# Router score turn-back in the MoE tail: one full 128×128 transpose per block in place of two pairs of 16-row transposes, with a new score-bank layout and semaphore counts

A Trainium2 kernel in raw Bass, reviewed for correctness before it was run.

## The reference

~~~python
import numpy as np
import jax
import jax.numpy as jnp
def _softmax(x, axis=-1):
    return jax.nn.softmax(x, axis=axis)
def _gelu(x):
    return jax.nn.gelu(x, approximate=True)
def _silu(x):
    return jax.nn.silu(x)
def _sigmoid(x):
    return jax.nn.sigmoid(x)
def _layernorm(x, axis=-1, eps=1e-05):
    m = jnp.mean(x, axis=axis, keepdims=True)
    v = jnp.var(x, axis=axis, keepdims=True)
    return (x - m) / jnp.sqrt(v + eps)
def _scatter_add(tgt, idx, src, axis=0):
    return tgt.at[idx].add(src)
def _segment_sum(src, seg, n):
    return jax.ops.segment_sum(src, seg, n)
kernel_name = 'mk_seq_preln_d1_jaxref_r2_7b48f2'
def setup_inputs(seed: int=0):
    np.random.seed(seed)
    _w = jnp.asarray
    def _L0_attn_setup():
        import jax, jax.numpy as jnp
        import numpy as np
        D_MODEL = 512
        D_STATE = 128
        key = jax.random.key(seed)
        ks = jax.random.split(key, 16)
        dm, ds = (D_MODEL, D_STATE)
        def lin(kw, kb, out_f, in_f):
            bound = 1.0 / np.sqrt(in_f)
            W = jax.random.uniform(kw, (out_f, in_f), jnp.float32, -bound, bound)
            b = jax.random.uniform(kb, (out_f,), jnp.float32, -bound, bound)
            return (W, b)
        x = jax.random.normal(ks[0], (8, 1024, dm), jnp.float32)
        A = jax.random.normal(ks[1], (ds, ds), jnp.float32) * 0.05
        B_w, B_b = lin(ks[2], ks[3], ds, dm)
        C_w, C_b = lin(ks[4], ks[5], dm, ds)
        D_w, D_b = lin(ks[6], ks[7], dm, dm)
        s_w1, s_b1 = lin(ks[8], ks[9], dm // 2, dm)
        s_w2, s_b2 = lin(ks[10], ks[11], ds, dm // 2)
        g_w, g_b = lin(ks[12], ks[13], dm, dm)
        return {'x': x, 'A': A, 'B_w': B_w, 'B_b': B_b, 'C_w': C_w, 'C_b': C_b, 'D_w': D_w, 'D_b': D_b, 's_w1': s_w1, 's_b1': s_b1, 's_w2': s_w2, 's_b2': s_b2, 'g_w': g_w, 'g_b': g_b}
    _L0_attn_in = _L0_attn_setup()
    def _L0_ffn_setup():
        import jax, jax.numpy as jnp
        import numpy as np
        B, S, H, E = (2, 4096, 512, 8)
        SCALE = 0.5
        key = jax.random.key(seed)
        k1, k2 = jax.random.split(key)
        x = jax.random.normal(k1, (B, S, H), dtype=jnp.float32)
        gate_w = jax.random.normal(k2, (E, H), dtype=jnp.float32) * 0.02
        coeff = SCALE * (1.0 + 0.05 * jnp.arange(E, dtype=jnp.float32))
        expert_w = coeff[:, None, None] * jnp.eye(H, dtype=jnp.float32)
        return {'x': x, 'gate_w': gate_w, 'expert_w': expert_w}
    _L0_ffn_in = _L0_ffn_setup()
    _d = {'L0_attn_x': _L0_attn_in['x'], 'L0_attn_A': _L0_attn_in['A'], 'L0_attn_B_w': _L0_attn_in['B_w'], 'L0_attn_B_b': _L0_attn_in['B_b'], 'L0_attn_C_w': _L0_attn_in['C_w'], 'L0_attn_C_b': _L0_attn_in['C_b'], 'L0_attn_D_w': _L0_attn_in['D_w'], 'L0_attn_D_b': _L0_attn_in['D_b'], 'L0_attn_s_w1': _L0_attn_in['s_w1'], 'L0_attn_s_b1': _L0_attn_in['s_b1'], 'L0_attn_s_w2': _L0_attn_in['s_w2'], 'L0_attn_s_b2': _L0_attn_in['s_b2'], 'L0_attn_g_w': _L0_attn_in['g_w'], 'L0_attn_g_b': _L0_attn_in['g_b'], 'L0_ffn_gate_w': _L0_ffn_in['gate_w'], 'L0_ffn_expert_w': _L0_ffn_in['expert_w']}
    _x0 = _d['L0_attn_x']
    _d['L0_attn_x'] = jax.random.normal(jax.random.fold_in(jax.random.key(seed), 1), (2, 4096, 512), dtype=_x0.dtype)
    del _x0
    return _d
def reference(L0_attn_x, L0_attn_A, L0_attn_B_w, L0_attn_B_b, L0_attn_C_w, L0_attn_C_b, L0_attn_D_w, L0_attn_D_b, L0_attn_s_w1, L0_attn_s_b1, L0_attn_s_w2, L0_attn_s_b2, L0_attn_g_w, L0_attn_g_b, L0_ffn_gate_w, L0_ffn_expert_w):
    def _L0_attn_ref(x, A, B_w, B_b, C_w, C_b, D_w, D_b, s_w1, s_b1, s_w2, s_b2, g_w, g_b):
        import jax, jax.numpy as jnp
        import numpy as np
        D_MODEL = 512
        D_STATE = 128
        s = jax.nn.sigmoid(jax.nn.silu(jnp.einsum('btd,hd->bth', x, s_w1) + s_b1) @ s_w2.T + s_b2)
        Bt = jnp.einsum('btd,sd->bts', x, B_w) + B_b
        u = Bt * s
        h0 = jnp.zeros((x.shape[0], A.shape[0]), x.dtype)
        def step(h, u_t):
            h = h @ A.T + u_t
            return (h, h)
        _, hs = jax.lax.scan(step, h0, jnp.swapaxes(u, 0, 1))
        hs = jnp.swapaxes(hs, 0, 1)
        y = jnp.einsum('bts,ds->btd', hs, C_w) + C_b + jnp.einsum('btd,ed->bte', x, D_w) + D_b
        gate = jax.nn.sigmoid(jnp.einsum('btd,ed->bte', x, g_w) + g_b)
        return y * gate
    def _L0_ffn_ref(x, gate_w, expert_w):
        import jax, jax.numpy as jnp
        import numpy as np
        B, S, H, E = (2, 4096, 512, 8)
        SCALE = 0.5
        scores = jnp.einsum('bsh,eh->bse', x, gate_w)
        chosen = jnp.argmax(scores, axis=-1)
        onehot = jax.nn.one_hot(chosen, gate_w.shape[0], dtype=x.dtype)
        expert_out = jnp.einsum('bsh,efh->bsef', x, expert_w)
        return x + jnp.einsum('bsef,bse->bsf', expert_out, onehot)
    x = L0_attn_x
    x = x + _L0_attn_ref(_layernorm(x, axis=-1), L0_attn_A, L0_attn_B_w, L0_attn_B_b, L0_attn_C_w, L0_attn_C_b, L0_attn_D_w, L0_attn_D_b, L0_attn_s_w1, L0_attn_s_b1, L0_attn_s_w2, L0_attn_s_b2, L0_attn_g_w, L0_attn_g_b)
    x = x + _L0_ffn_ref(_layernorm(x, axis=-1), L0_ffn_gate_w, L0_ffn_expert_w)
    return x
_drawn_inputs = setup_inputs
def setup_inputs(seed=0):
    import zlib
    import numpy as np
    out = dict(_drawn_inputs(seed))
    spreads = {}
    factors = {'L0_attn_B_b': 8.0,
     'L0_attn_D_b': 4.368,
     'L0_attn_s_w1': 6.165,
     'L0_attn_s_b1': 46.174,
     'L0_attn_s_w2': 6.0,
     'L0_attn_s_b2': 64.0,
     'L0_attn_g_b': 8.0}
    for name, (base, spread) in spreads.items():
        noise = np.random.default_rng([zlib.crc32(name.encode()), seed]).standard_normal(out[name].shape)
        drawn = base * np.exp(spread * noise) if base else spread * noise
        out[name] = jnp.asarray(drawn.astype(out[name].dtype))
    for name, factor in factors.items():
        out[name] = (out[name] * factor).astype(out[name].dtype)
    return out
~~~

## The kernel before

This version passed the check below.

Parts that the change does not touch are left out, as marked.

~~~python
import concourse.bass as bass
from concourse import mybir
from contextlib import ExitStack
def preln_ssm_moe_kernel(nc, x, A, B_w, B_b, C_w, C_b, D_w, D_b, s_w1, s_b1, s_w2, s_b2, g_w, g_b,
                         gate_w, expert_w, out):
    f32, f32r, bf16 = mybir.dt.float32, mybir.dt.float32r, mybir.dt.bfloat16
    i32, u16 = mybir.dt.int32, mybir.dt.uint16
    ALU, ACT, AX = mybir.AluOpType, mybir.ActivationFunctionType, mybir.AxisListType
    P = 128
    NB, S, D = x.shape
    NS = A.shape[0]
    DH = s_w1.shape[0]
    E = expert_w.shape[0]
    KD, KH = D // P, DH // P
    EPS = 1e-5
    TB = 512
    SB = TB // NB
    NT = TB // P
    NBLK = NB * S // TB
    LASTB = NBLK - 1
    J = 2
    PAIRS = SB // J
    CW = PAIRS * NB
    CH = PAIRS // 2
    CHUNK = 2 * J
    LEVELS = [2 ** i for i in range((CH - 1).bit_length())]
    NSTEP = 3 + len(LEVELS) + 1
    POWERS = [1, J] + [CHUNK * o for o in LEVELS]
    RW = D + 4
    SHIFT, RSTD, TID = D, D + 1, D + 2
    REG = NB * S + P
    DUMMY = E * REG
    SLOTS = NB * S // P + E - 1
    OOB = NB * S
    RING = 3
    M, R = 2 * NT, NT
    FULL = SLOTS // M
    LOOSE = 3
    EARLY = ((NBLK - 2) * TB // P - (E - 1)) // M
    FIRST = EARLY * M
    TABLE = max(FIRST, SLOTS - FIRST)
    AT_ONCE = 3
    MIXED = LOOSE * M
    SC_RANK, SC_COUNT, SC_TURN = 2 * NT * E, 3 * NT * E, 2 * P
    x_t = [x[n].rearrange("(b t p) d -> b p t d", t=SB // P, p=P) for n in range(NB)]
    out_rows = out.rearrange("n s d -> (n s) d")
    turned_w = nc.dram_tensor("turned_experts", (E, P, 2 * KD * D), f32, kind="Internal").ap()
    routed = nc.dram_tensor("routed_rows", (DUMMY + P, RW), f32, kind="Internal").ap()
    def wait(eng, sem, value):
        if not isinstance(value, int) or value > 0:
            eng.wait_ge(sem, value)
    with ExitStack() as keep:
        def psum(name):
            return keep.enter_context(nc.psum_tensor(name, [P, 512], f32))
        def sem(name):
            return keep.enter_context(nc.semaphore(name))
        def kb(name, shape, dt=f32):
            return keep.enter_context(nc.sbuf_tensor(name, shape, dt))
        Y = [psum(f"y{i}") for i in range(NT)]
        G, TP, SA, SC = psum("gates"), psum("turned"), psum("scan"), psum("scores")
        XT_BANKS = [SA, TP, G, SC]
        raw = kb("raw_weights", [P, RING, KD, D])
        ident = kb("ident", [P, P])
        tri, ones = kb("strictly_before", [P, P], bf16), kb("ones", [P, P], bf16)
        run = kb("list_ends", [P, E])
        e_iota = kb("expert_iota", [P, NT, E])
        end_rows = kb("list_end_rows", [1, E], i32)
        padrow = kb("padrow", [P, RW])
        gate = kb("gate", [P, NT, D])
        x_rows_odd = kb("x1_rows1", [P, NT, RW])
        x2T = kb("x1T_hi", [P, KD, 2 * P], f32r), kb("x1T_lo", [P, KD, 2 * P], f32r)
        scT = kb("scoresT", [2 * E, 2 * P])
        gateT = kb("gateT", [P, KD, 2, E], f32r)
        endp = kb("chunk_ends", [P, CH, 2, NB], f32r)
        carried = kb("carried_state", [P, NB])
        st1, st2 = kb("ln1_stats", [P, NT, 6]), kb("ln2_stats", [P, NT, 6])
        mv1, mv2 = kb("ln1_mean_var", [P, NT, 2]), kb("ln2_mean_var", [P, NT, 2])
        neg1, shift1 = kb("ln1_minus_mean", [P, NT]), kb("ln1_shift", [P, NT])
        gstat, gmean = kb("gate_w_stats", [E, 6]), kb("gate_w_mean", [E, 2])
        ve1, ve2 = kb("ln1_var_eps", [P, NT]), kb("ln2_var_eps", [P, NT])
        rs1, mhalf = kb("ln1_rstd", [P, NT]), kb("minus_half", [P, NT])
        negm2 = kb("ln2_minus_mean", [P, NT])
        scores = kb("score_sums", [P, NT, E])
        top, best = kb("top_score", [P, NT]), kb("best", [P, NT])
        hit, cand = kb("is_top", [P, NT, E]), kb("candidate", [P, NT, E])
        onehot = kb("onehot", [P, NT + 1, E], bf16)
        pos, picked = kb("list_position", [P, NT, E]), kb("picked_position", [P, NT, E])
        dest = [kb(f"dest{q}", [P, NT], i32) for q in range(2)]
        ids = [kb(f"ids{r}", [P, 1], i32) for r in range(R)]
        count, tiles_f, cum, gap = kb("list_count", [1, E]), kb("list_tiles", [1, E]), kb("tiles_upto", [1, E]), kb("list_gap", [1, E])
        tiles_i, tiles_s, zeros = kb("list_tiles_i", [1, E], i32), kb("list_tiles_s", [1, E], i32), kb("zeros_row", [1, E])
        taken = kb("tiles_taken", [1, E + 1])
        upto, before, shift = kb("taken_upto", [1, E]), kb("taken_before", [1, E]), kb("taken_shift", [1, E])
        slot_iota = kb("slot_iota", [1, TABLE])
# ... lines 95 to 103 left out
        with ExitStack() as main:
            def sb(name, shape, dt=f32):
                return main.enter_context(nc.sbuf_tensor(name, shape, dt))
            def pair(name, shape):
                return sb(name + "_hi", shape, f32r), sb(name + "_lo", shape, f32r)
            xrow = [sb("x1_rows0", [P, NT, RW]), x_rows_odd]
# ... lines 110 to 125 left out
        with ExitStack() as later:
            def at(name, shape, dt=f32r):
                return later.enter_context(nc.sbuf_tensor(name, shape, dt))
# ... lines 129 to 136 left out
        S_ = {}
# ... lines 138 to 159 left out
        out_sent = [sem(f"out_sent{r}") for r in range(R)]
        def counted_waits(eng, *waits):
            waits = [(sem, v if isinstance(v, int) else eng.to_reg(v)) for sem, v in waits]
            eng.wait_ge(S_["ident_made"], 1)
# ... lines 164 to 178 left out
        JOBS = []
# ... lines 180 to 193 left out
        RAW_NEED = [32, 16, 16]
        PREP_BANKS, POW_BANK = Y[:NT - 1], Y[NT - 1]
        JOB_LOAD = ([(S_["s1_loaded"], 16)] * KD + [(raw_loaded[0], RAW_NEED[0])] * 2
# ... lines 197 to 201 left out
        PK = [1] + [2 ** i for i in range(1, POWERS[-1].bit_length() - 1)]
# ... lines 203 to 208 left out
        ROUNDS = [[("T", 1, 0, 0)], [("T", 2, 1, 1), ("P", 2, 1, 1)],
# ... lines 210 to 212 left out
        COPIED = [sum(len(done) for done in ROUNDS[:n]) for n in range(len(ROUNDS) + 1)]
        STAGES = [[("pow", 0), ("pow", 1), ("pow", 2), ("job", 0), ("pow", 3), ("job", 1), ("job", 2), ("pow", 4)]
# ... lines 215 to 233 left out
        x1_joined = [yb[:, j, :] for j in range(2)]
        def score_bank(b):
            return Y[NT // 2] if b == LASTB else SC
        odd_rnorm = raw_flat[:, M * RW + 2 * D:M * RW + 3 * D]
# ... lines 238 to 252 left out
        def _(sp):
# ... lines 254 to 380 left out
            def flip_odd(m, turn):
                n, q, nq = odd(m, turn)
                counted_waits(sp, (S_["odd_halves"], n + 1), (S_["odd_joined"], n - 1))
                sp.dma_start_transpose(odd_flipped[q], odd_halves[q]).then_inc(odd_flip[q], 16)
            def load_two(s, m, turn):
# ... lines 386 to 403 left out
            sp.wait_ge(S_["row_table"], 2)
            with sp.Fori(EARLY, FULL) as u:
                for m in range(0, M, 2):
                    load_two(u * M + m, m, u)
            for s in range(FULL * M, SLOTS - 1, 2):
                load_two(s, s % M, FULL)
            load_slot(SLOTS - 1, (SLOTS - 1) % M)
            for d in (SLOTS - 4, SLOTS - 2):
                flip_odd(d % M, d // M)
        @block.gpsimd
        def _(pool):
            made = [nc.gpsimd.memset(mhalf[:], -0.5), nc.gpsimd.memset(ident[:], 0.0),
                    nc.gpsimd.memset(tri[:], 1.0), nc.gpsimd.memset(ones[:], 1.0),
                    nc.gpsimd.memset(padrow[:], 0.0),
                    nc.gpsimd.memset(xrow[0][:, :, D:RW], 0.0), nc.gpsimd.memset(xrow[1][:, :, D:RW], 0.0),
                    nc.gpsimd.memset(zeros[:], 0.0), nc.gpsimd.memset(onehot[:, NT, :], 0.0), nc.gpsimd.memset(taken[:], 0.0)]
            for ins in made:
                ins.then_inc(S_["consts_made"], 1)
            pool.wait_ge(S_["consts_made"], len(made))
            nc.gpsimd.affine_select(out=ident[:], in_=ident[:], compare_op=ALU.not_equal, fill=1.0, base=0,
                                    pattern=[[-1, P]], channel_multiplier=1).then_inc(S_["ident_made"], 1)
            nc.gpsimd.affine_select(out=tri[:], in_=tri[:], compare_op=ALU.is_gt, fill=0.0, base=0,
                                    pattern=[[1, P]], channel_multiplier=-1).then_inc(S_["consts2_made"], 1)
            for tile, pattern, mult in ((run[:], [[REG, E]], 0), (e_iota[:], [[0, NT], [1, E]], 0),
                                        (slot_iota[:], [[1, TABLE]], 0)):
                nc.gpsimd.iota(tile, pattern=pattern, base=0, channel_multiplier=mult,
                               allow_small_or_imprecise_dtypes=True).then_inc(S_["consts2_made"], 1)
            nc.gpsimd.memset(padrow[:].bitcast(i32)[:, TID:TID + 1], OOB).then_inc(S_["pad_made"], 1)
            for q in range(2):
                nc.gpsimd.iota(xrow[q][:].bitcast(i32)[:, :, TID].rearrange("p (n t) -> p n t", n=NB),
                               pattern=[[S, NB], [P, SB // P]], base=(q - 2) * SB,
                               channel_multiplier=1).then_inc(S_["ids_ready"], 1)
            def rstd1(b):
                counted_waits(pool, (S_["mv1_ready"], b + 1))
                nc.gpsimd.tensor_scalar(ve1[:], mv1[:, :, 1], EPS, None, ALU.add).then_inc(S_["ve1_ready"], 1)
                pool.wait_ge(S_["ve1_ready"], b + 1)
                wait(pool, S_["xn_ready"], NT * b)
                nc.gpsimd.tensor_tensor(rs1[:], ve1[:], mhalf[:], ALU.pow).then_inc(S_["rstd1_ready"], 1)
                counted_waits(pool, (S_["shift1_ready"], b))
                nc.gpsimd.tensor_scalar(neg1[:], mv1[:, :, 0], -1.0, None, ALU.mult).then_inc(S_["neg1_ready"], 1)
                counted_waits(pool, (S_["neg1_ready"], b + 1), (S_["rstd1_ready"], b + 1))
                nc.gpsimd.tensor_tensor(shift1[:], neg1[:], rs1[:], ALU.mult).then_inc(S_["shift1_ready"], 1)
            def residual(b, q):
                pool.wait_ge(xres_loaded[q], 16 * NB * (b // 2 + 1))
                for i in range(NT):
                    pool.wait_ge(S_["gate_ready"], NT * b + i + 1)
                    pool.wait_ge(S_["yb_ready"], NT * b + i + 1)
                    for part in (slice(0, D // 2), slice(D // 2, D)):
                        ins = nc.gpsimd.tensor_tensor(yb[:, i, part], yb[:, i, part], gate[:, i, part], ALU.mult)
                    ins.then_inc(S_["gated"], 1)
                    pool.wait_ge(S_["gated"], NT * b + i + 1)
                    for part in (slice(0, D // 2), slice(D // 2, D)):
                        ins = nc.gpsimd.tensor_tensor(xrow[q][:, i, part], xrow[q][:, i, part], yb[:, i, part], ALU.add)
                    ins.then_inc(S_["x1_ready"], 1)
            def rstd2(b, q):
                row_i = xrow[q][:].bitcast(i32)[:, :, TID]
                counted_waits(pool, (S_["mv2_ready"], b + 1))
                nc.gpsimd.tensor_scalar(ve2[:], mv2[:, :, 1], EPS, None, ALU.add).then_inc(S_["ve2_ready"], 1)
                pool.wait_ge(S_["ve2_ready"], b + 1)
                nc.gpsimd.tensor_tensor(xrow[q][:, :, RSTD], ve2[:], mhalf[:], ALU.pow).then_inc(S_["rstd2_ready"], 1)
                counted_waits(pool, (S_["shift_ready"], b))
                nc.gpsimd.tensor_scalar(negm2[:], mv2[:, :, 0], -1.0, None, ALU.mult).then_inc(S_["negm2_ready"], 1)
                counted_waits(pool, (S_["rstd2_ready"], b + 1), (S_["negm2_ready"], b + 1))
                nc.gpsimd.tensor_tensor(xrow[q][:, :, SHIFT], negm2[:], xrow[q][:, :, RSTD], ALU.mult
                                        ).then_inc(S_["shift_ready"], 1)
                counted_waits(pool, (S_["ids_ready"], b + 2))
                nc.gpsimd.tensor_scalar(row_i, row_i, float(2 * SB), None, ALU.add).then_inc(S_["ids_ready"], 1)
            def scatter(b, q, tiles=range(NT)):
                counted_waits(pool, (S_["dest_ready"], b + 1), (S_["shift_ready"], b + 1),
                              (S_["ids_ready"], b + 3))
                for i in tiles:
# ... lines 475 to 477 left out
            def add_identity(b, j):
                f = expert_piece(b, j)[1]
                pool.wait_ge(w_loaded[j], 16 * (b + 1))
                part = w_raw[j][:, f * P:(f + 1) * P]
                nc.gpsimd.tensor_tensor(part, part, ident[:], ALU.add).then_inc(w_ident[j], 1)
            def body(b, q):
                if b > 0:
# ... lines 485 to 498 left out
            def slot_rows_of(s, m, turn):
                r, rturn = kept(s, m, turn)
                counted_waits(pool, (row_loaded[m], 16 * (turn + 1)), (out_sent[r], 16 * rturn))
                nc.gpsimd.tensor_copy(ids[r][:], rows[m].bitcast(i32)[:, TID:TID + 1]).then_inc(S_["slot_ids"], 1)
            def slot_store(s, r):
                counted_waits(pool, (S_["slot_result"], s + 1), (S_["slot_ids"], s + 1))
                nc.gpsimd.indirect_dma_start(
                    out=out_rows, out_offset=bass.IndirectOffsetOnAxis(ap=ids[r][:, 0:1], axis=0),
# ... lines 507 to 527 left out
        def _(act):
# ... lines 529 to 531 left out
            def prep(stage):
                for what, n in STAGES[stage]:
                    if what == "pow":
                        act.wait_ge(S_["pow_psum"], n + 1)
                        for i, (side, k, _, _) in enumerate(ROUNDS[n]):
                            nc.scalar.activation(tslot(k) if side == "T" else pslot(k),
                                                 POW_BANK[:, i * NS:(i + 1) * NS], ACT.Copy
                                                 ).then_inc(S_["pow_copied"], 1)
                    else:
                        act.wait_ge(S_["w_turned"], n + 1)
                        nc.scalar.activation(JOBS[n][2][0], job_view(n), ACT.Copy).then_inc(S_["w_hi"], 1)
            def powers_hi():
                act.wait_ge(S_["pow_copied"], COPIED[-1])
                nc.scalar.activation(AT[0][:].rearrange("p k s -> p (k s)"), powT[:, 0:len(POWERS) * NS],
                                     ACT.Copy).then_inc(S_["pow_hi"], 1)
            prep(0)
            act.wait_ge(S_["cols_loaded"], 16 * (KH + 2))
            def tail_hi(b, i):
# ... lines 550 to 552 left out
                else:
                    act.wait_ge(S_["x2T_psum"], x1_on_pe(b, i))
                    src = by_block(turn_bank(b, i))
                nc.scalar.activation(turned_rows(b, i)[0][:, :, i % 2 * P:(i % 2 + 1) * P], src, ACT.Copy
                                     ).then_inc(S_["x2T_hi"], 1)
            def halve_x1(b, i):
                act.wait_ge(S_["x1_ready"], NT * b + i + 1)
                nc.scalar.activation(x1_halves[i - 2].rearrange("p (h d) -> p h d", h=2), planes(xrow[b % 2][:, i, 0:D]), ACT.Copy
                                     ).then_inc(S_["x1_halves"], 1)
            def join_x1(b, i):
                act.wait_ge(x1_turned[i - 2], 16 * b)
                nc.scalar.activation(planes(x1_joined[i - 2]), x1_flipped[i - 2].rearrange("p (h k) t -> p h (k t)", h=2), ACT.Copy
                                     ).then_inc(S_["x1_joined"], 1)
            def scoresT(b, pair):
                act.wait_ge(S_["scoresT_psum"], 2 * b + pair + 1)
                nc.scalar.activation(scT[:], score_bank(b)[0:2 * E, SC_TURN:], ACT.Copy).then_inc(S_["scoresT_ready"], 1)
            def gates(b, i):
                act.wait_ge(S_["g_sum"], NT * b + i + 1)
                nc.scalar.activation(gate[:, i, :], gate[:, i, :], ACT.Sigmoid).then_inc(S_["gate_ready"], 1)
            def normalise1(b, i):
                act.wait_ge(S_["shift1_ready"], b + 1)
                nc.scalar.activation(xin[:, i, :], xin[:, i, :], ACT.Identity, bias=shift1[:, i:i + 1],
                                     scale=rs1[:, i:i + 1]).then_inc(S_["xn_ready"], 1)
            def halve(b, i):
                normalise1(b, i)
                n = turn_of(b, i)
                act.wait_ge(S_["xn_ready"], NT * b + i + 1)
                wait(act, x_turned[n % 2], 16 * (n // 2))
                nc.scalar.activation(halves[n % 2][:].rearrange("p (h d) -> p h d", h=2), planes(xin[:, i, :]), ACT.Copy
                                     ).then_inc(S_["x_halves"], 1)
            def halve_piece(b, j):
                act.wait_ge(w_ident[j], b + 1)
                wait(act, w_flip[j], 16 * b)
                nc.scalar.activation(w_halves[j].rearrange("p (h d) -> p h d", h=2), planes(w_raw[j]), ACT.Copy
                                     ).then_inc(w_halved[j], 1)
            def join_piece(b, j):
                act.wait_ge(w_flip[j], 16 * (b + 1))
                wait(act, w_low[j], b)
                nc.scalar.activation(planes(w_whole[j].rearrange("p k t -> p (k t)")),
                                     w_flipped[j].rearrange("p (h k) t -> p h (k t)", h=2), ACT.Copy
                                     ).then_inc(w_joined[j], 1)
                act.wait_ge(w_joined[j], b + 1)
                wait(act, w_sent[j], 16 * b)
                nc.scalar.activation(w_parts[j][:, 0], w_whole[j], ACT.Copy).then_inc(w_high[j], 1)
            def join(b, i):
                n = turn_of(b, i)
# ... lines 599 to 601 left out
                nc.scalar.activation(planes(joined[n % 2][:].rearrange("p k t -> p (k t)")),
                                     flipped[n % 2][:].rearrange("p (h k) t -> p h (k t)", h=2), ACT.Copy
                                     ).then_inc(S_["joined"], 1)
            def high(b, i):
                act.wait_ge(S_["joined"], turn_of(b, i) + 1)
                act.wait_ge(S_["g_psum"], NT * (b - 1) + i + 1)
                nc.scalar.activation(xT[0][:, :, i * P:(i + 1) * P], joined[turn_of(b, i) % 2][:], ACT.Copy
                                     ).then_inc(S_["xT_hi"], 1)
            def body(b):
# ... lines 611 to 623 left out
                for m in range(KH):
# ... lines 625 to 632 left out
                    act.wait_ge(S_["silu_ready"], KH * b + m + 1)
                    nc.scalar.activation(sT[0][:, m, :], (TP, G)[m][:], ACT.Copy).then_inc(S_["silu_hi"], 1)
                if b == 1:
                    join_piece(0, 0)
# ... lines 637 to 694 left out
                act.wait_ge(S_["h_sum"], b + 1)
                nc.scalar.activation(hT[0][:, :, 0, :], first_of, ACT.Copy).then_inc(S_["h_hi"], 1)
                if ahead:
                    if dma:
# ... lines 699 to 706 left out
            def slot_hi(s, m, turn):
                act.wait_ge(S_["slot_turned"], on_pe(s, m, turn))
                wait(act, S_["slot_psum"], s - 1)
                bank = (TP, SC)[m % 2]
                nc.scalar.activation(x2T[0][:, :, m % 2 * P:(m % 2 + 1) * P], by_block(bank), ACT.Copy).then_inc(S_["slot_hi"], 1)
            def slot_norm(s, m, turn):
                act.wait_ge(row_loaded[m], 16 * (turn + 1))
# ... lines 714 to 770 left out
        def _(dve):
# ... lines 772 to 777 left out
            def ln1_mv(b):
                counted_waits(dve, (S_["stats1"], NT * (b + 1)), (S_["rstd1_ready"], b), (S_["neg1_ready"], b))
                for i in range(NT):
                    ins = nc.vector.bn_aggr(mv1[:, i, :], st1[:, i, :])
# ... lines 782 to 849 left out
            def ln2_stats(b, q, i):
                dve.wait_ge(S_["x1_ready"], NT * b + i + 1)
                nc.vector.bn_stats(st2[:, i, :], xrow[q][:, i, 0:D]).then_inc(S_["stats2"], 1)
            def ln2_mv(b):
                counted_waits(dve, (S_["stats2"], NT * (b + 1)), (S_["rstd2_ready"], b), (S_["negm2_ready"], b))
                for i in range(NT):
                    ins = nc.vector.bn_aggr(mv2[:, i, :], st2[:, i, :])
                ins.then_inc(S_["mv2_ready"], 1)
            def tail_lo(b, i):
                dve.wait_ge(S_["x2T_hi"], NT * b + i + 1)
                hi, lo = [h[:, :, i % 2 * P:(i % 2 + 1) * P] for h in turned_rows(b, i)]
                src = x1_joined[i - 2].rearrange("p (k t) -> p k t", k=KD) if by_dma(b, i) else by_block(turn_bank(b, i))
                nc.vector.tensor_tensor(lo, src, hi.bitcast(f32), ALU.subtract
                                        ).then_inc(S_["x2T_lo"], 1)
            def choose(b):
                dve.wait_ge(S_["scores_psum"], 2 * b + 2)
                nc.vector.tensor_reduce(scores[:], score_bank(b)[:, 0:SC_RANK].rearrange("p (t h e) -> p t e h", h=2, e=E),
                                        AX.X, ALU.add).then_inc(S_["scores_ready"], 1)
                dve.wait_ge(S_["scores_ready"], b + 1)
                nc.vector.tensor_reduce(top[:], scores[:], AX.X, ALU.max).then_inc(S_["top_ready"], 1)
                dve.wait_ge(S_["top_ready"], b + 1)
                nc.vector.tensor_tensor(hit[:], scores[:], top[:].unsqueeze(2).to_broadcast([P, NT, E]), ALU.is_ge
                                        ).then_inc(S_["hit_ready"], 1)
                dve.wait_ge(S_["hit_ready"], b + 1)
                nc.vector.scalar_tensor_tensor(cand[:], hit[:], -float(E), e_iota[:], ALU.mult, ALU.add
                                               ).then_inc(S_["cand_ready"], 1)
                dve.wait_ge(S_["cand_ready"], b + 1)
                nc.vector.tensor_reduce(best[:], cand[:], AX.X, ALU.min).then_inc(S_["best_ready"], 1)
                dve.wait_ge(S_["best_ready"], b + 1)
                nc.vector.tensor_tensor(onehot[:, 0:NT, :], cand[:], best[:].unsqueeze(2).to_broadcast([P, NT, E]),
                                        ALU.is_equal).then_inc(S_["onehot_ready"], 1)
            def place(b, q, turn):
                ranks = score_bank(b)[:, SC_RANK:SC_RANK + NT * E].rearrange("p (t e) -> p t e", e=E)
                dve.wait_ge(S_["rank_psum"], b + 1)
                wait(dve, S_["run_ready"], b)
                nc.vector.tensor_tensor(pos[:], ranks, run[:].unsqueeze(1).to_broadcast([P, NT, E]), ALU.add
                                        ).then_inc(S_["pos_ready"], 1)
                dve.wait_ge(S_["pos_ready"], b + 1)
                nc.vector.tensor_tensor(picked[:], pos[:], onehot[:, 0:NT, :], ALU.mult).then_inc(S_["picked_ready"], 1)
                nc.vector.tensor_tensor(run[:], score_bank(b)[:, SC_COUNT:SC_COUNT + E], run[:], ALU.add
                                        ).then_inc(S_["run_ready"], 1)
                dve.wait_ge(S_["picked_ready"], b + 1)
# ... lines 892 to 899 left out
            def list_tiles(round_up):
# ... lines 901 to 904 left out
                then(nc.vector.tensor_copy(tiles_f[:], tiles_s[:]))
                then(nc.vector.tensor_tensor(tiles_f[:], tiles_f[:], taken[:, 0:E], ALU.subtract))
                then(nc.vector.tensor_tensor_scan(cum[:], tiles_f[:], zeros[:], 0.0, ALU.add, ALU.add))
            def list_gaps():
# ... lines 909 to 963 left out
            def add_identity(b, j):
                f = expert_piece(b, j)[1]
                dve.wait_ge(w_loaded[j], 16 * (b + 1))
                part = w_raw[j][:, f * P:(f + 1) * P]
                nc.vector.tensor_tensor(part, part, ident[:], ALU.add).then_inc(w_ident[j], 1)
            def low_piece(b, j):
                dve.wait_ge(w_high[j], b + 1)
# ... lines 971 to 1180 left out
        def _(pe):
# ... lines 1182 to 1185 left out
            WARM = [0, 3, 5, 0, 0]
# ... lines 1187 to 1242 left out
            def tail_turn(b, q, i, between=None):
# ... lines 1244 to 1251 left out
                for k in range(KD):
                    ins = nc.tensor.transpose(turn_bank(b, i)[:, k * P:(k + 1) * P], xrow[q][:, i, k * P:(k + 1) * P], ident[:])
                    if k == KD - 1:
                        ins.then_inc(S_["x2T_psum"], 1)
                    if between:
                        score_product(b, 0, (i - NT // 2) * KD + k)
            SCORE_ORDER = [(0, k) for k in range(KD - 1)] + [(1, k) for k in range(KD)] + [(0, KD - 1)]
            def score_product(b, pair, n):
                a, k = SCORE_ORDER[n]
                if n == 0:
                    pe.wait_ge(S_["x2T_lo"], NT * b + 2 * pair + 2)
                part = turned_rows(b, 2 * pair)[a][:, k, :]
                if a:
                    nc.tensor.matmul(score_bank(b)[0:E, SC_TURN:], gateT[:, k, 0, :], part, start=False, stop=False)
                else:
                    ins = nc.tensor.matmul(score_bank(b)[0:2 * E, SC_TURN:], gateT[:, k].rearrange("p h e -> p (h e)"), part,
                                           start=(n == 0), stop=(k == KD - 1))
                    if k == KD - 1:
                        ins.then_inc(S_["scoresT_psum"], 1)
            def tail_scores(b, pair):
                for n in range(2 * KD):
                    score_product(b, pair, n)
            def tail_back(b, pair):
                counted_waits(pe, (S_["scoresT_ready"], 2 * b + pair + 1))
                for i in range(2):
                    at = (2 * pair + i) * 2 * E
                    ins = nc.tensor.transpose(score_bank(b)[:, at:at + 2 * E], scT[:, i * P:(i + 1) * P], ident[0:2 * E, 0:2 * E])
                ins.then_inc(S_["scores_psum"], 1)
            def tail_ranks(b):
                pe.wait_ge(S_["onehot_ready"], b + 1)
                bank = score_bank(b)
                nc.tensor.matmul(bank[:, SC_RANK:SC_COUNT + E], tri[:], onehot[:].rearrange("p t e -> p (t e)"),
                                 start=True, stop=False)
                for i in range(1, NT + 1):
                    ins = nc.tensor.matmul(bank[:, SC_RANK + i * E:SC_COUNT + E], ones[:],
                                           onehot[:, 0:NT + 1 - i, :].rearrange("p t e -> p (t e)"),
                                           start=False, stop=(i == NT))
                ins.then_inc(S_["rank_psum"], 1)
            def power(k):
                return [h[:, POWERS.index(k), :] for h in AT]
            def pairs(b, step, counted):
                pe.wait_ge(S_["scan_lo"], NSTEP * b + step)
                mm3(SA[:, 0:CW], power(1), [h[:] for h in zp]).then_inc(counted, 1)
            def chunks(b, step, k, o):
                pe.wait_ge(S_["scan_lo"], NSTEP * b + step)
                before = endp[:, 0:CH - o].rearrange("p c h n -> p (c h n)")
                for h, a in enumerate(power(k)):
                    ins = nc.tensor.matmul(SA[:, 0:2 * (CH - o) * NB], a, before, start=(h == 0), stop=(h == 1))
                ins.then_inc(S_["scan_psum"], 1)
            def to_pairs(b):
# ... lines 1302 to 1310 left out
            def body(b, q):
# ... lines 1312 to 1314 left out
                else:
                    for i in range(NT):
                        pe.wait_ge(S_["xn_ready"], i + 1)
                        for k in range(KD):
                            ins = nc.tensor.transpose(XT_BANKS[i][:, k * P:(k + 1) * P],
                                                      xin[:, i, k * P:(k + 1) * P], ident[:])
                        ins.then_inc(S_["xT_psum"], 1)
# ... lines 1322 to 1371 left out
                    for n in range(KD):
                        score_product(b - 1, 0, n)
                gates(b, 0, 1, 2)
                over(b, 0)
                if tail and not by_dma(b - 1, 3):
                    tail_turn(b - 1, 1 - q, 3, True)
                elif tail:
                    for n in range(KD, 2 * KD):
                        score_product(b - 1, 0, n)
                gates(b, 0, 3)
                y_dense(b, 2, 0)
                over(b, 1)
                y_dense(b, 2, 1, 2, 3)
                over(b, 2)
                gates(b, 1, 0, 1)
                if tail:
                    tail_back(b - 1, 0)
                if not by_dma(b - 1, NT - 1):
                    gates(b, 1, 2)
                    over(b, 3)
                    gates(b, 1, 3)
                    if tail:
                        tail_scores(b - 1, 1)
                    over(b, 4)
                    y_dense(b, 3, 0, 1)
                    if tail:
                        tail_back(b - 1, 1)
                    over(b, 5)
                    gates(b, 2, 0, 1)
                    to_middles(b)
                    gates(b, 2, 2, 3)
                    y_dense(b, 3, 2)
                    down(b)
                    y_dense(b, 3, 3)
                else:
                    over(b, 3)
                    gates(b, 1, 2, 3)
                    over(b, 4)
                    y_dense(b, 3, 0, 1)
                    over(b, 5)
                    y_dense(b, 3, 2)
                    gates(b, 2, 0)
                    to_middles(b)
                    gates(b, 2, 1)
                    tail_scores(b - 1, 1)
                    gates(b, 2, 2, 3)
                    down(b)
                    y_dense(b, 3, 3)
                    tail_back(b - 1, 1)
                gates(b, 3, 0, 1, 2)
                if tail:
                    tail_ranks(b - 1)
                gates(b, 3, 3)
            for b in range(NBLK):
                body(b, b % 2)
            flat = We[:].rearrange("p e h k d -> p (e h k d)")
            def slot_turn(s, m, turn):
                bank = (TP, SC)[m % 2]
                pe.wait_ge(S_["slot_norm"], on_pe(s, m, turn))
                wait(pe, S_["slot_lo"], s - 1)
                for k in range(KD):
                    ins = nc.tensor.transpose(bank[:, k * P:(k + 1) * P], rnorm[m % 2][:, k * P:(k + 1) * P], ident[:])
                ins.then_inc(S_["slot_turned"], 1)
            def slot_product(s, m, early):
                if early and s % NT == 0:
                    last = s + NT - 1
                    counted_waits(pe, (S_["experts_in"], pe.value_load(slot_need[0:1, last:last + 1], min_val=16 * AT_ONCE, max_val=16 * E)))
                first = pe.value_load(slot_expert[0:1, bass.ds(s, 1)], min_val=0, max_val=(E - 1) * 2 * KD * D)
                pe.wait_ge(S_["slot_lo"], s + 1)
                wait(pe, S_["slot_result"], s - 1)
                for k in range(KD):
                    for a, w in ((0, 0), (0, 1), (1, 0)):
                        ins = nc.tensor.matmul(Y[m % 2][:], x2T[a][:, k, m % 2 * P:(m % 2 + 1) * P], flat[:, bass.ds(first + (w * KD + k) * D, D)],
                                               start=(k == 0 and a == 0 and w == 0), stop=(k == KD - 1 and a == 1))
                ins.then_inc(S_["slot_psum"], 1)
            def slot(s, m, turn):
                slot_turn(s, m, turn)
                slot_product(s - 1, (m - 1) % M, True)
            def two_slots(s, m, turn):
                slot_turn(s, m, turn)
                slot_product(s - 1, (m - 1) % M, False)
                slot_product(s, m, False)
            def last_tail(s):
                if s in (3, 4, 7, 8):
                    tail_turn(LASTB, 1, (3, 4, 7, 8).index(s))
                if s == 8:
                    pe.wait_ge(S_["yb_ready"], NT * LASTB + NT // 2 + 1)
                    tail_scores(LASTB, 0)
                elif s == 10:
                    tail_back(LASTB, 0)
                elif s == 11:
                    tail_scores(LASTB, 1)
                elif s == 13:
                    tail_back(LASTB, 1)
                elif s == 15:
                    tail_ranks(LASTB)
            pe.wait_ge(S_["x2T_lo"], NT * LASTB)
            slot_turn(0, 0, 0)
            y_state(LASTB)
            pe.wait_ge(S_["run_ready"], LASTB)
            pe.wait_ge(S_["expert_table"], 1)
            pe.wait_ge(S_["need_table"], 1)
            for s in range(1, LOOSE * M):
                if s < 3:
                    pe.wait_ge(S_["yb_ready"], NT * LASTB + s)
                slot(s, s % M, s // M)
                last_tail(s)
            pe.wait_ge(S_["experts_in"], 16 * E)
            with pe.Fori(LOOSE, EARLY) as u:
# ... lines 1481 to 1488 left out
_INS = ["x", "A", "B_w", "B_b", "C_w", "C_b", "D_w", "D_b", "s_w1", "s_b1", "s_w2", "s_b2", "g_w", "g_b"]
_NAMES = ["L0_attn_" + n for n in _INS] + ["L0_ffn_gate_w", "L0_ffn_expert_w"]
def kernel(**inputs):
# ... lines 1492 to 1496 left out
    for name in _NAMES:
        a = np.ascontiguousarray(inputs[name])
        arrays[name] = a
        args.append(nc.dram_tensor(name, a.shape, mybir.dt.from_np(a.dtype), kind="ExternalInput").ap())
    shape = arrays["L0_attn_x"].shape
    args.append(nc.dram_tensor("out", shape, mybir.dt.float32, kind="ExternalOutput").ap())
# ... lines 1503 to 1506 left out
~~~

## The change

The router scores of a block's four row tiles are computed transposed, two tiles at a time, and must be turned back to tokens-on-partitions before the argmax. This version parks each tile's 16 score rows at its own 32-partition offset of a zeroed [128, 128] `scT`. A single PE transpose then turns all four tiles at once. `choose` reads the 16 useful columns of each 32-column group, the rank columns move to 128, and `scores_psum` counts once per block. This saves PE instructions and one PE wait per block.

~~~diff
--- before.py
+++ after.py
@@ -40,9 +40,10 @@
     FIRST = EARLY * M
     TABLE = max(FIRST, SLOTS - FIRST)
     AT_ONCE = 3
     MIXED = LOOSE * M
-    SC_RANK, SC_COUNT, SC_TURN = 2 * NT * E, 3 * NT * E, 2 * P
+    QUAD = P // NT
+    SC_RANK, SC_COUNT, SC_TURN = P, P + NT * E, 2 * P
     x_t = [x[n].rearrange("(b t p) d -> b p t d", t=SB // P, p=P) for n in range(NB)]
     out_rows = out.rearrange("n s d -> (n s) d")
     turned_w = nc.dram_tensor("turned_experts", (E, P, 2 * KD * D), f32, kind="Internal").ap()
     routed = nc.dram_tensor("routed_rows", (DUMMY + P, RW), f32, kind="Internal").ap()
@@ -68,9 +69,9 @@
         padrow = kb("padrow", [P, RW])
         gate = kb("gate", [P, NT, D])
         x_rows_odd = kb("x1_rows1", [P, NT, RW])
         x2T = kb("x1T_hi", [P, KD, 2 * P], f32r), kb("x1T_lo", [P, KD, 2 * P], f32r)
-        scT = kb("scoresT", [2 * E, 2 * P])
+        scT = kb("scoresT", [P, P])
         gateT = kb("gateT", [P, KD, 2, E], f32r)
         endp = kb("chunk_ends", [P, CH, 2, NB], f32r)
         carried = kb("carried_state", [P, NB])
         st1, st2 = kb("ln1_stats", [P, NT, 6]), kb("ln2_stats", [P, NT, 6])
@@ -415,9 +416,9 @@
             made = [nc.gpsimd.memset(mhalf[:], -0.5), nc.gpsimd.memset(ident[:], 0.0),
                     nc.gpsimd.memset(tri[:], 1.0), nc.gpsimd.memset(ones[:], 1.0),
                     nc.gpsimd.memset(padrow[:], 0.0),
                     nc.gpsimd.memset(xrow[0][:, :, D:RW], 0.0), nc.gpsimd.memset(xrow[1][:, :, D:RW], 0.0),
-                    nc.gpsimd.memset(zeros[:], 0.0), nc.gpsimd.memset(onehot[:, NT, :], 0.0), nc.gpsimd.memset(taken[:], 0.0)]
+                    nc.gpsimd.memset(zeros[:], 0.0), nc.gpsimd.memset(scT[:], 0.0), nc.gpsimd.memset(onehot[:, NT, :], 0.0), nc.gpsimd.memset(taken[:], 0.0)]
             for ins in made:
                 ins.then_inc(S_["consts_made"], 1)
             pool.wait_ge(S_["consts_made"], len(made))
             nc.gpsimd.affine_select(out=ident[:], in_=ident[:], compare_op=ALU.not_equal, fill=1.0, base=0,
@@ -564,9 +565,13 @@
                 nc.scalar.activation(planes(x1_joined[i - 2]), x1_flipped[i - 2].rearrange("p (h k) t -> p h (k t)", h=2), ACT.Copy
                                      ).then_inc(S_["x1_joined"], 1)
             def scoresT(b, pair):
                 act.wait_ge(S_["scoresT_psum"], 2 * b + pair + 1)
-                nc.scalar.activation(scT[:], score_bank(b)[0:2 * E, SC_TURN:], ACT.Copy).then_inc(S_["scoresT_ready"], 1)
+                for i in range(2):
+                    at = (2 * pair + i) * QUAD
+                    ins = nc.scalar.activation(scT[at:at + 2 * E, :], score_bank(b)[0:2 * E, SC_TURN + i * P:SC_TURN + (i + 1) * P],
+                                               ACT.Copy)
+                ins.then_inc(S_["scoresT_ready"], 1)
             def gates(b, i):
                 act.wait_ge(S_["g_sum"], NT * b + i + 1)
                 nc.scalar.activation(gate[:, i, :], gate[:, i, :], ACT.Sigmoid).then_inc(S_["gate_ready"], 1)
             def normalise1(b, i):
@@ -861,10 +866,11 @@
                 src = x1_joined[i - 2].rearrange("p (k t) -> p k t", k=KD) if by_dma(b, i) else by_block(turn_bank(b, i))
                 nc.vector.tensor_tensor(lo, src, hi.bitcast(f32), ALU.subtract
                                         ).then_inc(S_["x2T_lo"], 1)
             def choose(b):
-                dve.wait_ge(S_["scores_psum"], 2 * b + 2)
-                nc.vector.tensor_reduce(scores[:], score_bank(b)[:, 0:SC_RANK].rearrange("p (t h e) -> p t e h", h=2, e=E),
+                dve.wait_ge(S_["scores_psum"], b + 1)
+                parts = score_bank(b)[:, 0:SC_RANK].rearrange("p (t q) -> p t q", q=QUAD)[:, :, 0:2 * E]
+                nc.vector.tensor_reduce(scores[:], parts.rearrange("p t (h e) -> p t e h", e=E),
                                         AX.X, ALU.add).then_inc(S_["scores_ready"], 1)
                 dve.wait_ge(S_["scores_ready"], b + 1)
                 nc.vector.tensor_reduce(top[:], scores[:], AX.X, ALU.max).then_inc(S_["top_ready"], 1)
                 dve.wait_ge(S_["top_ready"], b + 1)
@@ -1270,14 +1276,11 @@
                         ins.then_inc(S_["scoresT_psum"], 1)
             def tail_scores(b, pair):
                 for n in range(2 * KD):
                     score_product(b, pair, n)
-            def tail_back(b, pair):
-                counted_waits(pe, (S_["scoresT_ready"], 2 * b + pair + 1))
-                for i in range(2):
-                    at = (2 * pair + i) * 2 * E
-                    ins = nc.tensor.transpose(score_bank(b)[:, at:at + 2 * E], scT[:, i * P:(i + 1) * P], ident[0:2 * E, 0:2 * E])
-                ins.then_inc(S_["scores_psum"], 1)
+            def tail_back(b):
+                counted_waits(pe, (S_["scoresT_ready"], 2 * b + 2))
+                nc.tensor.transpose(score_bank(b)[:, 0:P], scT[:], ident[:]).then_inc(S_["scores_psum"], 1)
             def tail_ranks(b):
                 pe.wait_ge(S_["onehot_ready"], b + 1)
                 bank = score_bank(b)
                 nc.tensor.matmul(bank[:, SC_RANK:SC_COUNT + E], tri[:], onehot[:].rearrange("p t e -> p (t e)"),
@@ -1383,10 +1386,8 @@
                 over(b, 1)
                 y_dense(b, 2, 1, 2, 3)
                 over(b, 2)
                 gates(b, 1, 0, 1)
-                if tail:
-                    tail_back(b - 1, 0)
                 if not by_dma(b - 1, NT - 1):
                     gates(b, 1, 2)
                     over(b, 3)
                     gates(b, 1, 3)
@@ -1394,9 +1395,9 @@
                         tail_scores(b - 1, 1)
                     over(b, 4)
                     y_dense(b, 3, 0, 1)
                     if tail:
-                        tail_back(b - 1, 1)
+                        tail_back(b - 1)
                     over(b, 5)
                     gates(b, 2, 0, 1)
                     to_middles(b)
                     gates(b, 2, 2, 3)
@@ -1416,9 +1417,9 @@
                     tail_scores(b - 1, 1)
                     gates(b, 2, 2, 3)
                     down(b)
                     y_dense(b, 3, 3)
-                    tail_back(b - 1, 1)
+                    tail_back(b - 1)
                 gates(b, 3, 0, 1, 2)
                 if tail:
                     tail_ranks(b - 1)
                 gates(b, 3, 3)
@@ -1456,14 +1457,12 @@
                     tail_turn(LASTB, 1, (3, 4, 7, 8).index(s))
                 if s == 8:
                     pe.wait_ge(S_["yb_ready"], NT * LASTB + NT // 2 + 1)
                     tail_scores(LASTB, 0)
-                elif s == 10:
-                    tail_back(LASTB, 0)
                 elif s == 11:
                     tail_scores(LASTB, 1)
                 elif s == 13:
-                    tail_back(LASTB, 1)
+                    tail_back(LASTB)
                 elif s == 15:
                     tail_ranks(LASTB)
             pe.wait_ge(S_["x2T_lo"], NT * LASTB)
             slot_turn(0, 0, 0)
~~~

## The check

The check is the build for the chip, then a run in the instruction-level simulator with its race detector on. The run must end, and the outputs must be finite and agree with the reference within bounds. The ways it can end:

A. it passes
B. a data race: two accesses to the same memory (SBUF, PSUM or DRAM) that nothing orders, a PSUM bank conflict among them
C. a semaphore race: a wait that different increments can meet, or an increment or clear that is not ordered with a wait and can change what the wait sees
D. deadlock or hang: instructions wait on each other for ever, whether the build finds the cycle, the simulator stops, or the run times out
E. NaN or inf turns up in an output or on the way
F. wrong values: finite, but they differ from the reference by more than the check allows
G. a read of memory that was never written or still holds another tile's data, or an access out of bounds
H. the build refuses the kernel: no space, an operand or instruction that the hardware rules do not allow, or a check of the builder such as low-precision accumulation
I. the chip stops the program with an error

## The review, before the run

**1. Pair 1 overwriting pair 0's transposed scores (highest risk).** Both pairs accumulate into the same place, `score_bank(b)[0:2 * E, SC_TURN:]`. ACT's `scoresT(b, 0)` must read pair 0 before PE starts pair 1.

Before, `tail_back(b, 0)` waited for `scoresT_ready >= 2b+1` ahead of `tail_scores(b, 1)` on PE. That call is gone. The only wait left in `score_product` in front of pair 1 is `pe.wait_ge(S_["x2T_lo"], NT * b + 2 * pair + 2)`, which is 4b+4.

That count comes from `tail_lo(b, 3)` on DVE, which waits for `x2T_hi` from `tail_hi(b, 3)` on ACT. So the order holds if ACT issues `scoresT(b, 0)` before `tail_hi(b, 3)`, or before other ACT work that PE awaits. If not, this is a data race and a same-bank, same-quadrant conflict, which the Trainium skill's PSUM page describes as an error on the chip.

The ACT body is not shown, so the evidence is indirect:
- The visible part of `tail_hi` has no wait protecting `turned_rows`, and only three lines are missing, enough for the DMA branch. If both pairs share one `x2T`, the earlier wait on `scoresT_psum` inside `scoresT(b, 0)` must protect the buffer. ACT then runs `scoresT(b, 0)` before `tail_hi(b, 2)`, and the new code is ordered.
- `join_x1` waits `16 * b`, so DMA turning appears to start at block 1, for tiles 2 and 3. There the turned rows arrive late, and pair 1 is scored only after `gates(b, 2, 1)`. `scoresT(b, 0)` very likely comes first.
- Block 0 is turned on PE, with pair 0's products interleaved into `tail_turn(..., 3, True)`. If pair 1 has its own buffer, ACT could run `tail_hi(0, 3)` first. This is the weakest case.
- For the last block, pair 0 is scored at s=8 and pair 1 at s=11. At s=11, `slot_product(10)` waits `slot_lo >= 11`, hence `slot_hi(10)` on ACT. The old turn-back at s=10 suggests `scoresT` at about s=9, which is ordered.

**2. `scT` reuse.** `scoresT(b+1, 0)` waits for a `scoresT_psum` count that PE raises after `tail_back(b)`. PE completes in order, so the read is finished. Pair 0 writes partitions 0–15 and 32–47; pair 1 writes 64–79 and 96–111. These do not overlap.

**3. Uninitialised rows.** The 16 unused rows of each quadrant are covered by `nc.gpsimd.memset(scT[:], 0.0)`. Pool waits `len(made)`, now 11, before it raises `ident_made`. PE waits on `ident_made` before it scores, so PE is ordered after the memset, and ACT follows through `scoresT_psum`. A hard-coded `consts_made` wait for the old total elsewhere would be stale; none is visible.

**4. Counts.** `scoresT_ready` rises once per pair, on the second copy, so 2b+2 covers four copies. `scores_psum` rises once per block, at one `tail_back` in either branch of `body` or at s=13. `choose` waits b+1, which matches. The final turn-back keeps its old place and threshold, so no new cycle appears.

**5. Bank layout.** Turned scores occupy 0–127, ranks and counts 128–167, transposed scores 256–511. Rank widths are 40−8i, equal to `(NT+1-i)*E`. `tail_ranks` waits for `onehot_ready`, so `choose` has finished reading.

**6. Accumulation bits.** No score group is open at the transpose. Each pair starts with `start=(n == 0)`, and the rank group starts with its own `start=True`.

**7. Indexing.** Tile t, half h, expert e sits at column 32t+8h+e. `[:, :, 0:2 * E]` and the `(h e)` split address exactly that, and X reduces h.

**8. Legality and space.** Output partitions start at 0, 32, 64, 96. All transpose operands are fp32. `scT` shrinks from 1024 to 512 bytes per partition.

**9. Numerics.** The same fp32 values are turned and summed.

Least trust: `tail_scores(b, 1)` for block 0, whose order now rests on ACT's issue order alone.

A 0.51, B 0.37, C 0.02, D 0.02, E 0.01, F 0.03, G 0.01, H 0.02, I 0.01

Forecast: A

## The result

The version failed with a data race.

~~~text
PsumBankConflict: PSUM bank conflict (core 0): PE WRITE(scores) and the earlier Activation READ(scores) both use PSUM bank 7, partitions 0-31, and nothing orders them: the earlier instruction is Activation instruction #88 and engine PE is only synchronized with Activation instructions through #86. Two engines may not access one 2048-byte PSUM bank within the same 32-partition quadrant at the same time, reads included and whether or not their bytes overlap (here partitions 0-15 on Activation and 0-15 on PE): the bank is one single-ported RAM per partition and the hardware does not arbitrate. On trn2 the NEFF runs to completion and NRT reports TRAINIUM_NC_ERROR_TYPE_PSUM_COLLISION (NRT_EXEC_COMPLETED_WITH_ERR, code 1004), a colliding read can return corrupted data and a colliding Activation or DVE write is mostly dropped; measured for every pairing of a PE write, an Activation read or write and a DVE read or write in one block, clean across quadrants and across banks. Order the two with a semaphore wait, or put them on different banks. (neuron-cc's scheduler fences such pairs, in a pass concourse does not run; Tile serializes the accesses to each PSUM bank.)
Prior Instruction I-3726 : ACT Activation out=[dt.float32@scoresT_set+4096:[[128, 16], [1, 128]]] in=[dt.float32@scores_set+384:[[512, 16], [1, 128]], 0, 1, 0] func=ActivationFunctionType.Copy  update:S[scoresT_ready]++1
Current Instruction I-9530 :  PE Matmult wait:S[x2T_lo]>=4 out=[dt.float32@scores_set+256:[[512, 16], [1, 256]]] in=[dt.float32r@x1T_late_hi_set:[[1024, 128], [1, 256]], dt.float32r@gateT_set:[[64, 128], [1, 16]]] start_tensor_calc=True stop_tensor_calc=False tile_size=(128, 32) tile_position=(0, 0) 
~~~

## The repair

A later version passed the same check. Against the failing version:

~~~diff
--- before.py
+++ after.py
@@ -1260,18 +1260,20 @@
                     if k == KD - 1:
                         ins.then_inc(S_["x2T_psum"], 1)
                     if between:
                         score_product(b, 0, (i - NT // 2) * KD + k)
             SCORE_ORDER = [(0, k) for k in range(KD - 1)] + [(1, k) for k in range(KD)] + [(0, KD - 1)]
             def score_product(b, pair, n):
                 a, k = SCORE_ORDER[n]
                 if n == 0:
                     pe.wait_ge(S_["x2T_lo"], NT * b + 2 * pair + 2)
+                    if pair > 0:
+                        counted_waits(pe, (S_["scoresT_ready"], 2 * b + pair))
                 part = turned_rows(b, 2 * pair)[a][:, k, :]
                 if a:
                     nc.tensor.matmul(score_bank(b)[0:E, SC_TURN:], gateT[:, k, 0, :], part, start=False, stop=False)
                 else:
                     ins = nc.tensor.matmul(score_bank(b)[0:2 * E, SC_TURN:], gateT[:, k].rearrange("p h e -> p (h e)"), part,
                                            start=(n == 0), stop=(k == KD - 1))
                     if k == KD - 1:
                         ins.then_inc(S_["scoresT_psum"], 1)
             def tail_scores(b, pair):
~~~

## Why

**The fault.** `tail_back(b, 0)` had two jobs. It turned pair 0's scores back, and its wait `counted_waits(pe, (S_["scoresT_ready"], 2 * b + pair + 1))` kept PE from starting pair 1 before ACT had copied pair 0 out of PSUM. The change removes the call and moves the only printed PE wait on `scoresT_ready` to the single `tail_back(b)`, which comes after `tail_scores(b, 1)`.

Both pairs still accumulate in the same place, `score_bank(b)[0:2 * E, SC_TURN:]`. The one wait that the printed scoring code now places on PE between ACT's read of pair 0 and pair 1's first matmul is `pe.wait_ge(S_["x2T_lo"], NT * b + 2 * pair + 2)`.

**Reading the message.**
- The PE matmul waits `x2T_lo>=4`. With NT = 4 this is 4·0 + 2·1 + 2, so it is `score_product(0, 1, 0)`. `start_tensor_calc=True` agrees with n = 0. It writes partitions 0–15, columns 256–511.
- The ACT instruction reads 128 columns from 384, which is `SC_TURN + P`, so i = 1. It writes `scoresT_set+4096`. At 128 elements per row that is partition 32, so `at` = 32 and pair = 0. It is the second copy of `scoresT(0, 0)`.
- The matmul overwrites the very columns being copied, so this is more than two neighbours sharing a bank.

**Why `x2T_lo` does not order them.** A count of 4 comes from `tail_lo(0, 3)` on DVE. That waits for `x2T_hi` at 4, hence for `tail_hi(0, 3)` on ACT. PE is thus ordered after `tail_hi(0, 3)` and everything ACT issued before it. Had `scoresT(0, 0)` been issued earlier than that, PE would have been synchronised with it.

The tool says PE is synchronised through ACT #86 and the copy is #88. So ACT issues `tail_hi(0, 3)` first and the copy afterwards. The matmul reads `x1T_late_hi_set`, not `x1T_hi`, so pair 1 of block 0 very probably has its own turned-row buffer, although the one that pair 0 reads is not printed. With separate buffers `tail_hi(0, 3)` need not wait for pair 0's products.

**The repair.** The lines that matter are `if pair > 0:` and `counted_waits(pe, (S_["scoresT_ready"], 2 * b + pair))`, placed at n = 0. For pair 1 this waits for 2b + 1, which is 1 in block 0. `scoresT_ready` rises once per pair, on the second copy, so this is exactly the completion of pair 0's read. It stands before the `start` matmul that overwrites the region.

This is a cure and not a way to quiet the check: the read is really finished. Pair 0 needs no such wait, because `tail_back(b)` has already waited for 2b + 2 before block b + 1 begins scoring. The later version passed with only this added.

**What has nothing to do with it.** The repair leaves untouched the `QUAD` layout, the zeroed `scT`, the full transpose, the strided view in `choose` and the once-per-block `scores_psum`. Splitting ACT's copy in two is not the cause either. The two copies are issued back to back with no wait between them, so the first should be #87, also past #86.

**Not settled.** The ACT body, `turned_rows` and `by_dma` are left out, so which branch of `body` block 0's tail takes is not shown. Nor is it shown whether other blocks were also unordered, since the message names one conflict.

## On a chip

Yes, whenever the two instructions overlap in time. The Trainium skill's page "PSUM — Partial Sum Buffer" says that a TensorE write and a ScalarE read in one bank and quadrant raise `PSUM_COLLISION` (status 1004) and that the colliding read mostly returns wrong data; even without a collision, a late copy would read pair 1's sums as pair 0's scores. Whether they overlap in practice rests on timing that no run above shows.

## The review in hindsight

The review found the removed wait, the one that remained, the ACT order on which safety now depended and the block that failed. It wrote "If pair 1 has its own buffer, ACT could run `tail_hi(0, 3)` first. This is the weakest case." That is the cause, yet it chose A.

The weak step was "If both pairs share one `x2T`". Sharing was taken as the likelier reading because no guard was visible in `tail_hi`. The missing guard fits a separate buffer equally well, and the tool names one, `x1T_late_hi_set`.

The printed PE code leaned the other way. In `tail_turn` each transpose comes before its interleaved `score_product`. For i = 3, k = KD − 1, the transpose raises `x2T_psum`, and only then does product 2·KD − 1 raise `scoresT_psum`. On that path tile 3 becomes ready for `tail_hi` just before pair 0's scores become ready for `scoresT`, so ACT running `tail_hi(b, 3)` first is the natural order.

No printed line ordered the read before the overwrite, so the suspicion was still open when the forecast was made. The findings on counts, layout and the zeroed rows agree with the repair, which leaves those parts alone.

## What to carry to other kernels

When a change removes or merges an instruction that carried a semaphore wait, list every buffer that wait protected, not only the operand of the removed instruction. Here a wait before a transpose also guarded the reuse of the PSUM region that the transpose's input had been copied from. A wait on another engine's chain does not cover work that the engine issues after the link that is waited on, so check where the reader stands relative to that link. If no line shows that it comes earlier, look for a wait on the reader's own completion count in front of the overwriting `start` matmul.
